# Pairwise bilinear embedding interactions feeding a three-layer MLP

A Trainium2 kernel in raw Bass, and a series of changes to it. Each change is traced through the code, then its result is given.

The kernel looks up 39 embeddings per sample, forms 741 pairwise bilinear products, and feeds them with dense features through a three-layer network. Eight of the nine smallest tables are read by one-hot matmuls, and the other 31 features are gathered by GpSimd DMAs, split into high and low parts and stacked. One list, `STEPS`, drives the scalar, vector and tensor engines: 95 chunks of two tiles go through the three-slot PSUM ring `t_ps`, are multiplied into the ring `prod`, and are summed into `z_ps` in 48 batches. The sync engine streams 14 weight pieces through `w_raw`, `w_parts`, the DRAM tensor `w_split` and `w_ring`. Counting semaphores order every handover between engines, and `e_stack_late` takes over the bytes of the early buffers once those are finished with.

## The inputs

The reference program's inputs, by name, type and shape:

~~~text
dense_ctx: float32 [512, 16]
ids: int32 [512, 39]
tbl_0: float32 [125000, 32]
tbl_1: float32 [1000, 32]
tbl_2: float32 [1250, 32]
tbl_3: float32 [1000, 32]
tbl_4: float32 [1250, 32]
tbl_5: float32 [1250, 32]
tbl_6: float32 [12500, 32]
tbl_7: float32 [1250, 32]
tbl_8: float32 [1250, 32]
tbl_9: float32 [125000, 32]
tbl_10: float32 [1250, 32]
tbl_11: float32 [12500, 32]
tbl_12: float32 [1250, 32]
tbl_13: float32 [12500, 32]
tbl_14: float32 [12500, 32]
tbl_15: float32 [125000, 32]
tbl_16: float32 [1250, 32]
tbl_17: float32 [1000, 32]
tbl_18: float32 [125000, 32]
tbl_19: float32 [125000, 32]
tbl_20: float32 [1250, 32]
tbl_21: float32 [1250, 32]
tbl_22: float32 [12500, 32]
tbl_23: float32 [1250, 32]
tbl_24: float32 [1000, 32]
tbl_25: float32 [12500, 32]
tbl_26: float32 [1000, 32]
tbl_27: float32 [12500, 32]
tbl_28: float32 [1000, 32]
tbl_29: float32 [125000, 32]
tbl_30: float32 [1000, 32]
tbl_31: float32 [12500, 32]
tbl_32: float32 [1250, 32]
tbl_33: float32 [1250, 32]
tbl_34: float32 [1000, 32]
tbl_35: float32 [1250, 32]
tbl_36: float32 [12500, 32]
tbl_37: float32 [12500, 32]
tbl_38: float32 [1000, 32]
W_top1: float32 [757, 512]
b_top1: float32 [512]
W_top2: float32 [512, 256]
b_top2: float32 [256]
W_top3: float32 [256, 1]
L0_rec_w: float32 [32, 741, 32]
~~~

## The kernel

This version passes the check below.

~~~python
import concourse.bass as bass
from concourse import mybir
from contextlib import ExitStack
F = 39
D = 32
B = 512
P = 128
BT = B // P
Q = P // D
NBLK = (F + Q - 1) // Q
ROWS = [125000, 1000, 1250, 1000, 1250, 1250, 12500, 1250, 1250, 125000, 1250, 12500, 1250, 12500, 12500, 125000, 1250,
        1000, 125000, 125000, 1250, 1250, 12500, 1250, 1000, 12500, 1000, 12500, 1000, 125000, 1000, 12500, 1250, 1250,
        1000, 1250, 12500, 12500, 1000]
KH = 125
NHOT = 2
HOT = sorted(range(F), key=lambda f: ROWS[f])[:Q * NHOT]
ORDER = HOT + [f for f in range(F) if f not in HOT]
J = [max(ROWS[ORDER[Q * n + q]] for q in range(Q)) // KH for n in range(NHOT)]
JMAX = max(J)
NPAIR = F * (F - 1) // 2
DENSE = 16
H1, H2 = 512, 256
def pair_index(i, j):
    return i * F - i * (i + 1) // 2 + (j - i - 1)
def plan():
    chunks = []
    for f in range(F):
        n = f // Q
        cross = [(m, [(f, tuple(range(Q)))]) for m in range(n)]
        for m in range(0, n - 1, 2):
            chunks.append((f, cross[m:m + 2]))
        if n % 2:
            if f % 2:
                chunks.append((f, [(n - 1, [(f - 1, tuple(range(Q)))]), cross[n - 1]]))
            elif f == F - 1:
                chunks.append((f, [cross[n - 1], (n, [(Q * n + 1, (0,)), (Q * n + 2, (1,)), (Q * n, (2,))])]))
        if f % Q == Q - 1:
            a = Q * n
            chunks.append((f, [(n, [(a + 1, (0, 2, 3))]), (n, [(a + 2, (0,)), (a, (3,)), (a + 3, (2,))])]))
    return chunks
CHUNKS = plan()
TILES = [t for _, tiles in CHUNKS for t in tiles]
PARTS = [(m, f, qs) for m, parts in TILES for f, qs in parts]
NT, NW = len(TILES), len(PARTS)
FIRST_TILE = [sum(len(t) for _, t in CHUNKS[:k]) for k in range(len(CHUNKS) + 1)]
FIRST_PART = [sum(len(p) for _, t in CHUNKS[:k] for _, p in t) for k in range(len(CHUNKS) + 1)]
PIECE = 16
NPIECE = (NW + PIECE - 1) // PIECE
WC = PIECE * P // Q
ROWS_T = P // Q
KT = (NT + ROWS_T - 1) // ROWS_T
NBATCH = (NT + Q - 1) // Q
TBUF, WRING, EHL, NAT = 3, 3, 3, 3
PRODS = 7
FLUSH = (3, 5)
def z_row(t, q):
    return t // ROWS_T, D * (t % Q) + Q * ((t % ROWS_T) // Q) + q
def batch_of(t):
    return t // Q
def last_chunk_of(batch):
    last = min(Q * batch + Q, NT) - 1
    return next(k for k in range(len(CHUNKS)) if FIRST_TILE[k + 1] > last)
def steps():
    out = [("table", 0), ("weights", 0)]
    piece = NHOT
    for n in range(NHOT):
        stacks = [("feature", Q * (n - 1) + q) for q in range(Q)] if n else []
        if n + 1 < NHOT:
            out += [("table", n + 1), ("weights", n + 1)]
        for j in range(J[n]):
            if stacks and j % 2 == 0:
                out.append(stacks.pop(0))
            out.append(("slice", n, j))
            if piece < NPIECE and (n or j >= W_FROM):
                out.append(("weights", piece))
                piece += 1
        out += stacks + [("picked", n)]
    out += [("weights", i) for i in range(piece, NPIECE)]
    layer1 = [(done, (use, m)) for use, done in enumerate(FLUSH) for m in range(H1 // P)]
    next_layer1 = 0
    first_use = [next((k for k, c in enumerate(CHUNKS) if any(g == f for _, p in c[1] for g, _ in p)), len(CHUNKS))
                 for f in range(F)]
    need = [min(first_use[f:]) for f in range(F)]
    split, stack = Q * NHOT, Q * (NHOT - 1)
    def stacked():
        nonlocal stack
        out.append(("feature", stack))
        stack += 1
        if stack > Q * NHOT and (stack % Q == 0 or stack == F):
            out.append(("block", (stack - 1) // Q))
    for k in range(len(CHUNKS)):
        while split < F and need[split] <= k + AHEAD_SPLIT:
            if split - stack >= EHL - 1:
                stacked()
            else:
                out.append(("split", split))
                split += 1
        while stack < F and need[stack] <= k + AHEAD_STACK:
            stacked()
        out.append(("chunk", k))
        if layer1 and k >= max(last_chunk_of(layer1[0][0] * ROWS_T // Q - 1) + 5, next_layer1):
            out.append(("layer1", *layer1.pop(0)[1]))
            next_layer1 = k + LAYER1_GAP
    for _, unit in layer1:
        out.append(("layer1", *unit))
    return out
LAYER1_GAP = 3
W_FROM = 2
WBUF = 4
AHEAD_SPLIT = 5
AHEAD_STACK = 2
STEPS = steps()
SPARE = [s for s in STEPS if s[0] in ("feature", "block", "layer1")]
USE = {s: n for n, s in enumerate(SPARE)}
def tower(nc, dense_t, ids_t, tables, hot_ids, hot_rows, pick_c, w_dense, w1_z, w1_dense, b1_t, w2_t, b2_t, w3_t, ident_c, select_c, out):
    fp32 = mybir.dt.float32
    fp32r = mybir.dt.float32r
    bf16 = mybir.dt.bfloat16
    fp16 = mybir.dt.float16
    int32 = mybir.dt.int32
    ALU = mybir.AluOpType
    ACT = mybir.ActivationFunctionType
    w_split = nc.dram_tensor("w_split", (NPIECE, 2, P, WC), fp32, kind="Internal").ap()
    ctx = ExitStack()
    with ctx:
        def sb(name, shape, dt=fp32):
            return ctx.enter_context(nc.sbuf_tensor(name, shape, dt))
        def sem(name):
            return ctx.enter_context(nc.semaphore(name))
        ids = sb("ids_sb", [P, (F - Q * NHOT) * BT], mybir.dt.int32)
        e_nat = sb("e_nat", [P, NAT, BT, Q, D])
        e_parts = sb("e_parts", [P, EHL, BT, 2, 2, D], fp32r)
        e_stack_hot = sb("e_stack_hot", [P, Q * NHOT, B], fp32r)
        e_blk = sb("e_blk", [P, NBLK, B])
        w_ring = sb("w_ring", [P, WRING, PIECE, P], fp32r)
        prod = sb("prod", [P, PRODS, 2, B])
        z = sb("z", [P, KT, B])
        w1 = sb("w1", [P, KT, H1])
        w1d = sb("w1d", [DENSE, H1])
        dense = sb("dense", [DENSE, B])
        w2 = sb("w2", [P, H1 // P, H2])
        w3 = sb("w3", [P, H2 // P])
        b1 = sb("b1", [P, H1 // P])
        b2 = sb("b2", [P, H2 // P])
        h1 = sb("h1", [P, H1 // P, B])
        h2 = prod[:, 0]
        y = prod[0:1, 1, 0, :]
        ident = sb("ident", [P, P])
        select = sb("select", [P, 2 * D - Q])
        ident_r = sb("ident_r", [P, P], fp32r)
        with ExitStack() as early:
            def early_sb(name, shape, dt):
                return early.enter_context(nc.sbuf_tensor(name, shape, dt))
            w_raw = early_sb("w_raw", [P, WBUF, WC], fp32)
            w_parts = early_sb("w_parts", [P, WBUF, 2, WC], fp32r)
            table = early_sb("table", [KH, NHOT, Q, JMAX, D], fp32)
            table_parts = early_sb("table_parts", [KH, 2, 3, Q, JMAX, D], bf16)
            hot_ids_16 = early_sb("hot_ids_16", [KH, 2, Q * B], fp16)
            row_of = early_sb("row_of", [KH, NHOT * JMAX], fp32)
            pick_in = early_sb("pick_in", [P, 2, P], fp32)
            pick = early_sb("pick", [P, 2, P], fp32r)
            e_high_t = early_sb("e_high_t", [P, B], fp32r)
            e_low_t = early_sb("e_low_t", [P, B], fp32r)
        e_stack_late = sb("e_stack_late", [P, F - Q * NHOT, B], fp32r)
        hot_ids_in = [a[0:KH, 0:Q, :].rearrange("p a b -> p (a b)").bitcast(int32) for a in (h1, w1)]
        onehot = z[0:KH].rearrange("p a b -> p (a b)").bitcast(bf16).rearrange("p (a b) -> p a b", a=KT // 2)
        def e_stack(f):
            return e_stack_hot[:, f, :] if f < Q * NHOT else e_stack_late[:, f - Q * NHOT, :]
        t_ps = [ctx.enter_context(nc.psum_tensor(f"t_ps{i}", [P, 2, B], fp32)) for i in range(TBUF)]
        z_ps = ctx.enter_context(nc.psum_tensor("z_ps", [P, B], fp32))
        spare = ctx.enter_context(nc.psum_tensor("spare", [P, B], fp32))
        h1_ps = [t_ps[m // 2][:, m % 2, :] for m in range(H1 // P)]
        h2_ps = [t_ps[2][:, m, :] for m in range(H2 // P)]
        y_ps = z_ps[0:1, :]
        ids_in = sem("ids_in")
        consts_in = sem("consts_in")
        top_in = sem("top_in")
        table_in = [sem(f"table_in{n}") for n in range(NHOT)]
        hot_ids_arrived = [sem(f"hot_ids_arrived{n}") for n in range(2)]
        pick_ready = sem("pick_ready")
        table_high = sem("table_high")
        table_rest = sem("table_rest")
        table_mid = sem("table_mid")
        table_low = sem("table_low")
        hot_ids_ready = sem("hot_ids_ready")
        onehot_ready = sem("onehot_ready")
        onehot_used = sem("onehot_used")
        picked_out = sem("picked_out")
        hot_high = sem("hot_high")
        hot_low = sem("hot_low")
        gathered = [sem(f"gathered{f}") for f in range(F)]
        pad_zeroed = sem("pad_zeroed")
        e_high = sem("e_high")
        e_low = sem("e_low")
        spare_filled = sem("spare_filled")
        spare_out = sem("spare_out")
        w_raw_in = [sem(f"w_raw_in{i}") for i in range(WBUF)]
        w_high = sem("w_high")
        w_low = sem("w_low")
        w_saved = [sem(f"w_saved{i}") for i in range(WBUF)]
        w_loaded = [sem(f"w_loaded{i}") for i in range(WRING)]
        t_ready = sem("t_ready")
        prod_ready = sem("prod_ready")
        summed = sem("summed")
        z_out = sem("z_out")
        h1_sum = sem("h1_sum")
        h1_added = sem("h1_added")
        h1_ready = sem("h1_ready")
        h2_sum = sem("h2_sum")
        h2_ready = sem("h2_ready")
        y_sum = sem("y_sum")
        y_ready = sem("y_ready")
        y_stored = sem("y_stored")
        def rows_twice(f):
            rows = e_nat[:, f // Q % NAT, :, f % Q, :]
            return bass.AP(rows.tensor, rows.offset, [rows.ap[0], rows.ap[1], [0, 2], rows.ap[2]])
        block = ctx.enter_context(nc.Block())
        @block.gpsimd
        def _(pool):
            nc.gpsimd.memset(e_blk[P - D:P, NBLK - 1, :], 0.0).then_inc(pad_zeroed, 1)
            pool.wait_ge(ids_in, 16)
            def gather(f):
                if f % Q == 0 and f // Q >= NAT + NHOT:
                    pool.wait_ge(spare_filled, USE["block", f // Q - NAT] + 1)
                for bt in range(BT):
                    at = (f - Q * NHOT) * BT + bt
                    pool.indirect_dma_start(
                        out=e_nat[:, f // Q % NAT, bt, f % Q, :], out_offset=None, in_=tables[ORDER[f]],
                        in_offset=bass.IndirectOffsetOnAxis(ap=ids[:, at:at + 1], axis=0),
                    ).then_inc(gathered[f], 16)
            for f in range(Q * NHOT, F):
                gather(f)
        @block.sync
        def _(sp):
            def raw(i):
                sp.dma_start(w_raw[:, i % WBUF, :], w_dense[i]).then_inc(w_raw_in[i % WBUF], 16)
            def load(i):
                sp.wait_ge(w_saved[i % WBUF], 16 * (i // WBUF + 1))
                if i >= WRING:
                    last = PIECE * (i - WRING + 1)
                    sp.wait_ge(t_ready, next(k for k in range(len(CHUNKS)) if FIRST_PART[k + 1] >= last) + 1)
                for s in range(2):
                    piece = w_split[i, s]
                    twice = bass.AP(piece.tensor, piece.offset, [[0, 2], [Q * WC, D], [1, Q * WC]])
                    sp.dma_start(w_ring[2 * D * s:2 * D * (s + 1), i % WRING].bitcast(fp32).rearrange("p a b -> p (a b)"),
                                 twice).then_inc(w_loaded[i % WRING], 16)
            def hot(n):
                if n >= 2:
                    sp.wait_ge(hot_ids_ready, n - 1)
                every = hot_ids[n]
                every = bass.AP(every.tensor, every.offset, [[0, KH], [1, Q * B]])
                sp.dma_start(hot_ids_in[n % 2], every).then_inc(hot_ids_arrived[n % 2], 16)
                for q in range(Q):
                    rows = tables[ORDER[Q * n + q]].rearrange("(p j) x -> p j x", p=KH)
                    sp.dma_start(table[:, n, q, 0:rows.shape[1], :], rows).then_inc(table_in[n], 16)
            sp.dma_start(ids[:], ids_t).then_inc(ids_in, 16)
            hot(0)
            raw(0)
            sp.dma_start(row_of[:], hot_rows).then_inc(consts_in, 16)
            sp.dma_start(pick_in[:], pick_c).then_inc(consts_in, 16)
            sp.dma_start(ident[:], ident_c).then_inc(consts_in, 16)
            sp.dma_start(select[:], select_c).then_inc(consts_in, 16)
            for n in range(1, NHOT):
                hot(n)
            for i in range(1, WBUF):
                raw(i)
            for i in range(NPIECE):
                sp.wait_ge(w_high, i + 1)
                sp.wait_ge(w_low, i + 1)
                sp.dma_start(w_split[i].rearrange("s p x -> p s x"),
                             w_parts[:, i % WBUF].bitcast(fp32)).then_inc(w_saved[i % WBUF], 16)
                if i + WBUF < NPIECE:
                    raw(i + WBUF)
                if 1 <= i <= WRING:
                    load(i - 1)
            sp.wait_ge(hot_ids_ready, NHOT)
            for tile, source in ((w1, w1_z), (w1d, w1_dense), (dense, dense_t), (w2, w2_t), (w3, w3_t), (b1, b1_t),
                                 (b2, b2_t)):
                sp.dma_start(tile[:], source).then_inc(top_in, 16)
            for i in range(WRING, NPIECE):
                load(i)
            sp.wait_ge(y_ready, 1)
            sp.dma_start(out.rearrange("b o -> o b"), y).then_inc(y_stored, 16)
            sp.wait_ge(y_stored, 16)
        @block.scalar
        def _(act):
            z_taken = 0
            top_waited = False
            def take_z():
                nonlocal z_taken
                last = min(ROWS_T // Q * (z_taken + 1), NBATCH)
                act.wait_ge(summed, last)
                nc.scalar.copy(z[:, z_taken, :], z_ps[:]).then_inc(z_out, 1)
                z_taken += 1
            for step in STEPS:
                if step[0] == "weights":
                    i = step[1]
                    act.wait_ge(w_raw_in[i % WBUF], 16 * (i // WBUF + 1))
                    if i >= WBUF:
                        act.wait_ge(w_saved[i % WBUF], 16 * (i // WBUF))
                    nc.scalar.copy(w_parts[:, i % WBUF, 0, :], w_raw[:, i % WBUF, :]).then_inc(w_high, 1)
                elif step[0] == "split":
                    f = step[1]
                    act.wait_ge(gathered[f], 16 * BT)
                    if f >= Q * NHOT + EHL:
                        act.wait_ge(spare_filled, USE["feature", f - EHL] + 1)
                    nc.scalar.copy(e_parts[:, f % EHL, :, :, 0, :], rows_twice(f)).then_inc(e_high, 1)
                elif step[0] == "feature":
                    f = step[1]
                    if f == Q * NHOT:
                        for i in range(WBUF):
                            act.wait_ge(w_saved[i], 16 * len(range(i, NPIECE, WBUF)))
                    act.wait_ge(spare_filled, USE[step] + 1)
                    nc.scalar.copy(e_stack(f), spare[:]).then_inc(spare_out, 1)
                elif step[0] == "table":
                    n = step[1]
                    act.wait_ge(table_in[n], 16 * Q)
                    if n >= 2:
                        act.wait_ge(onehot_used, sum(J[:n - 1]))
                    part = [table_parts[:, n % 2, i, :, 0:J[n], :] for i in range(3)]
                    nc.scalar.copy(part[0], table[:, n, :, 0:J[n], :]).then_inc(table_high, 1)
                    act.wait_ge(table_rest, n + 1)
                    nc.scalar.copy(part[1], table[:, n, :, 0:J[n], :]).then_inc(table_mid, 1)
                elif step[0] == "picked":
                    n = step[1]
                    act.wait_ge(onehot_used, sum(J[:n + 1]))
                    nc.scalar.copy(e_blk[:, n, :], z_ps[:]).then_inc(picked_out, 1)
                    act.wait_ge(picked_out, n + 1)
                    if n:
                        act.wait_ge(spare_filled, USE["feature", Q * n - 1] + 1)
                    nc.scalar.copy(e_high_t[:], e_blk[:, n, :]).then_inc(hot_high, 1)
                elif step[0] == "block":
                    n = step[1]
                    rows = min(F - Q * n, Q) * D
                    act.wait_ge(spare_filled, USE[step] + 1)
                    nc.scalar.copy(e_blk[0:rows, n, :], spare[0:rows, :]).then_inc(spare_out, 1)
                elif step[0] == "layer1" and step[1] == 0:
                    m = step[2]
                    if not top_waited:
                        act.wait_ge(top_in, 16 * 7)
                        top_waited = True
                    act.wait_ge(spare_filled, USE[step] + 1)
                    nc.scalar.activation(h1[:, m, :], spare[:], ACT.Identity, bias=b1[:, m:m + 1]).then_inc(spare_out, 1)
                elif step[0] == "chunk":
                    if z_taken < KT - 1 and step[1] >= last_chunk_of(ROWS_T // Q * (z_taken + 1) - 1) + 3:
                        take_z()
            while z_taken < KT:
                take_z()
            for m in range(H1 // P):
                act.wait_ge(h1_added, m + 1)
                nc.scalar.activation(h1[:, m, :], h1[:, m, :], ACT.Relu).then_inc(h1_ready, 1)
            for m in range(H2 // P):
                act.wait_ge(h2_sum, m + 1)
                nc.scalar.activation(h2[:, m, :], h2_ps[m], ACT.Relu, bias=b2[:, m:m + 1]).then_inc(h2_ready, 1)
            act.wait_ge(y_sum, 1)
            nc.scalar.copy(y, y_ps).then_inc(y_ready, 1)
        @block.vector
        def _(dve):
            dve.wait_ge(pad_zeroed, 1)
            dve.wait_ge(consts_in, 16 * 4)
            nc.vector.tensor_copy(ident_r[:], ident[:])
            nc.vector.tensor_copy(pick[:], pick_in[:]).then_inc(pick_ready, 1)
            for step in STEPS:
                if step[0] == "table":
                    n = step[1]
                    dve.wait_ge(hot_ids_arrived[n % 2], 16 * (n // 2 + 1))
                    nc.vector.tensor_copy(hot_ids_16[:, n % 2, :], hot_ids_in[n % 2]).then_inc(hot_ids_ready, 1)
                    part = [table_parts[:, n % 2, i, :, 0:J[n], :] for i in range(3)]
                    rest = table[:, n, :, 0:J[n], :]
                    dve.wait_ge(table_high, n + 1)
                    nc.vector.tensor_tensor(rest, rest, part[0], ALU.subtract).then_inc(table_rest, 1)
                    dve.wait_ge(table_mid, n + 1)
                    nc.vector.tensor_tensor(part[2], rest, part[1], ALU.subtract).then_inc(table_low, 1)
                elif step[0] == "slice":
                    n, j = step[1:]
                    dve.wait_ge(hot_ids_ready, n + 1)
                    at = sum(J[:n]) + j
                    if at >= KT // 2:
                        dve.wait_ge(onehot_used, at - KT // 2 + 1)
                    nc.vector.tensor_scalar(onehot[:, at % (KT // 2), :], hot_ids_16[:, n % 2, :],
                                            row_of[:, n * JMAX + j:n * JMAX + j + 1], None,
                                            ALU.is_equal).then_inc(onehot_ready, 1)
                elif step[0] == "picked":
                    n = step[1]
                    dve.wait_ge(hot_high, n + 1)
                    nc.vector.tensor_tensor(e_low_t[:], e_blk[:, n, :], e_high_t[:].bitcast(fp32),
                                            ALU.subtract).then_inc(hot_low, 1)
                elif step[0] == "weights":
                    i = step[1]
                    dve.wait_ge(w_high, i + 1)
                    nc.vector.tensor_tensor(w_parts[:, i % WBUF, 1, :], w_raw[:, i % WBUF, :],
                                            w_parts[:, i % WBUF, 0, :].bitcast(fp32), ALU.subtract).then_inc(w_low, 1)
                elif step[0] == "split":
                    f = step[1]
                    dve.wait_ge(e_high, f - Q * NHOT + 1)
                    nc.vector.tensor_tensor(e_parts[:, f % EHL, :, :, 1, :], rows_twice(f),
                                            e_parts[:, f % EHL, :, :, 0, :].bitcast(fp32), ALU.subtract).then_inc(e_low, 1)
                elif step[0] == "chunk":
                    k = step[1]
                    tiles = CHUNKS[k][1]
                    first, n = tiles[0][0], len(tiles)
                    by = e_blk[:, first:first + 2, :]
                    if tiles[-1][0] == first:
                        by = e_blk[:, first:first + 1, :].to_broadcast([P, n, B])
                    dve.wait_ge(t_ready, k + 1)
                    if tiles[-1][0] < NHOT:
                        dve.wait_ge(picked_out, tiles[-1][0] + 1)
                    else:
                        dve.wait_ge(spare_out, USE["block", tiles[-1][0]] + 1)
                    if k >= PRODS:
                        dve.wait_ge(summed, batch_of(FIRST_TILE[k - PRODS + 1] - 1) + 1)
                    nc.vector.tensor_tensor(prod[:, k % PRODS, 0:n, :], t_ps[k % TBUF][:, 0:n, :], by,
                                            ALU.mult).then_inc(prod_ready, 1)
                elif step[0] == "layer1" and step[1] == 1:
                    m = step[2]
                    dve.wait_ge(spare_filled, USE[step] + 1)
                    nc.vector.tensor_tensor(h1[:, m, :], spare[:], h1[:, m, :], ALU.add).then_inc(spare_out, 1)
            for m in range(H1 // P):
                dve.wait_ge(h1_sum, m + 1)
                nc.vector.tensor_tensor(h1[:, m, :], h1_ps[m], h1[:, m, :], ALU.add).then_inc(h1_added, 1)
        @block.tensor
        def _(pe):
            batches = 0
            def sums(upto):
                nonlocal batches
                while batches < NBATCH and last_chunk_of(batches) < upto:
                    b = batches
                    pe.wait_ge(prod_ready, last_chunk_of(b) + 1)
                    per = ROWS_T // Q
                    if b == 0:
                        pe.wait_ge(picked_out, NHOT)
                    elif b % per == 0:
                        pe.wait_ge(z_out, b // per)
                    for t in range(Q * b, min(Q * b + Q, NT)):
                        k = next(k for k in range(len(CHUNKS)) if FIRST_TILE[k + 1] > t)
                        g, at = t % Q, Q * (b % per)
                        last = nc.tensor.matmul(z_ps[D * g:D * (g + 1), :], select[:, D - Q - at:2 * D - Q - at],
                                                prod[:, k % PRODS, t - FIRST_TILE[k], :],
                                                start=(b % per == 0), stop=(b % per == per - 1 or t + Q >= NT))
                    last.then_inc(summed, 1)
                    batches += 1
            def spare_free(step):
                if USE[step]:
                    pe.wait_ge(spare_out, USE[step])
            stacks = 0
            pe.wait_ge(pick_ready, 1)
            top_waited = False
            for step in STEPS:
                if step[0] == "slice":
                    n, j = step[1:]
                    pe.wait_ge(table_low, n + 1)
                    if n and j == 0:
                        pe.wait_ge(picked_out, n)
                    at = sum(J[:n]) + j
                    pe.wait_ge(onehot_ready, at + 1)
                    for i in range(3):
                        for q in range(Q):
                            last = nc.tensor.matmul(z_ps[D * q:D * (q + 1), :], table_parts[:, n % 2, i, q, j, :],
                                                    onehot[:, at % (KT // 2), q * B:(q + 1) * B],
                                                    start=(j == 0 and i == 0), stop=(j == J[n] - 1 and i == 2))
                    last.then_inc(onehot_used, 1)
                elif step[0] == "feature" and step[1] < Q * NHOT:
                    f = step[1]
                    pe.wait_ge(hot_low, f // Q + 1)
                    spare_free(step)
                    rows = slice(D * (f % Q), D * (f % Q + 1))
                    nc.tensor.matmul(spare[:], pick[rows, 0, :], e_high_t[rows, :], start=True, stop=False)
                    nc.tensor.matmul(spare[:], pick[rows, 1, :], e_low_t[rows, :], start=False,
                                     stop=True).then_inc(spare_filled, 1)
                elif step[0] == "feature":
                    f = step[1]
                    pe.wait_ge(e_low, f - Q * NHOT + 1)
                    spare_free(step)
                    for bt in range(BT):
                        parts = e_parts[:, f % EHL, bt].rearrange("p r s x -> p (r s x)")
                        last = nc.tensor.matmul(spare[:, bt * P:(bt + 1) * P], parts, ident_r[:], start=True, stop=True)
                    last.then_inc(spare_filled, 1)
                elif step[0] == "block":
                    n = step[1]
                    fs = min(F - Q * n, Q)
                    spare_free(step)
                    for bt in range(BT):
                        last = nc.tensor.transpose(spare[0:fs * D, bt * P:(bt + 1) * P],
                                                   e_nat[:, n % NAT, bt, 0:fs, :].rearrange("p f x -> p (f x)"), ident[:])
                    last.then_inc(spare_filled, 1)
                elif step[0] == "layer1":
                    use, m = step[1:]
                    cols = slice(m * P, (m + 1) * P)
                    if not top_waited:
                        pe.wait_ge(top_in, 16 * 7)
                        top_waited = True
                    spare_free(step)
                    pe.wait_ge(z_out, FLUSH[use])
                    kts = range(FLUSH[use - 1] if use else 0, FLUSH[use])
                    if use == 0:
                        nc.tensor.matmul(spare[:], w1d[:, cols], dense[:], start=True, stop=False)
                    for kt in kts:
                        last = nc.tensor.matmul(spare[:], w1[:, kt, cols], z[:, kt, :],
                                                start=(use > 0 and kt == kts[0]), stop=(kt == kts[-1]))
                    last.then_inc(spare_filled, 1)
                elif step[0] == "chunk":
                    k = step[1]
                    sums(k - TBUF + 1)
                    if k >= TBUF:
                        pe.wait_ge(prod_ready, k - TBUF + 1)
                    part = FIRST_PART[k]
                    for n, (m, parts) in enumerate(CHUNKS[k][1]):
                        for at, (f, qs) in enumerate(parts):
                            i = part // PIECE
                            if part % PIECE == 0:
                                pe.wait_ge(w_loaded[i % WRING], 32 * (i // WRING + 1))
                            if USE["feature", f] + 1 > stacks:
                                stacks = USE["feature", f] + 1
                                pe.wait_ge(spare_out, stacks)
                            last = nc.tensor.matmul(t_ps[k % TBUF][:, n, :], w_ring[:, i % WRING, part % PIECE, :],
                                                    e_stack(f), start=(at == 0), stop=(at == len(parts) - 1))
                            part += 1
                    last.then_inc(t_ready, 1)
            sums(len(CHUNKS))
            pe.wait_ge(z_out, KT)
            for m in range(H1 // P):
                for kt in range(FLUSH[-1], KT):
                    last = nc.tensor.matmul(h1_ps[m], w1[:, kt, m * P:(m + 1) * P], z[:, kt, :],
                                            start=(kt == FLUSH[-1]), stop=(kt == KT - 1))
                last.then_inc(h1_sum, 1)
            for kt in range(H1 // P):
                pe.wait_ge(h1_ready, kt + 1)
                for m in range(H2 // P):
                    last = nc.tensor.matmul(h2_ps[m], w2[:, kt, m * P:(m + 1) * P], h1[:, kt, :],
                                            start=(kt == 0), stop=(kt == H1 // P - 1))
                    if kt == H1 // P - 1:
                        last.then_inc(h2_sum, 1)
            for m in range(H2 // P):
                pe.wait_ge(h2_ready, m + 1)
                last = nc.tensor.matmul(y_ps, w3[:, m:m + 1], h2[:, m, :], start=(m == 0), stop=(m == H2 // P - 1))
            last.then_inc(y_sum, 1)
def lay_out(inputs):
    import numpy as np
    def array(name):
        return np.ascontiguousarray(inputs[name])
    arrays = {f"tbl_{f}": array(f"tbl_{f}") for f in range(F)}
    ids = array("ids")[:, ORDER]
    arrays["hot_ids"] = np.ascontiguousarray(ids.T[:Q * NHOT].reshape(NHOT, Q * B))
    arrays["ids"] = np.ascontiguousarray(ids.reshape(BT, P, F).transpose(1, 2, 0)[:, Q * NHOT:].reshape(P, -1))
    arrays["dense"] = np.ascontiguousarray(array("dense_ctx").T)
    w = array("L0_rec_w")
    parts = np.zeros((D, NPIECE * PIECE, Q, D), w.dtype)
    for n, (m, f, qs) in enumerate(PARTS):
        for q in qs:
            a, b = ORDER[f], ORDER[Q * m + q]
            parts[:, n, q, :] = w[:, pair_index(b, a), :] if b < a else w[:, pair_index(a, b), :].T
    arrays["w"] = np.ascontiguousarray(parts.reshape(D, NPIECE, Q * WC).transpose(1, 0, 2).reshape(NPIECE, P, WC))
    w1 = array("W_top1")
    w1_z = np.zeros((P, KT, H1), w1.dtype)
    for t, (m, parts_) in enumerate(TILES):
        kt = z_row(t, 0)[0]
        for f, qs in parts_:
            for q in qs:
                a, b = ORDER[f], ORDER[Q * m + q]
                w1_z[z_row(t, q)[1], kt] = w1[pair_index(min(a, b), max(a, b))]
    arrays["w1_z"] = w1_z
    arrays["w1_dense"] = np.ascontiguousarray(w1[NPAIR:])
    arrays["b1"] = np.ascontiguousarray(array("b_top1").reshape(H1 // P, P).T)
    arrays["w2"] = np.ascontiguousarray(array("W_top2").reshape(H1 // P, P, H2).transpose(1, 0, 2))
    arrays["b2"] = np.ascontiguousarray(array("b_top2").reshape(H2 // P, P).T)
    arrays["w3"] = np.ascontiguousarray(array("W_top3").reshape(H2 // P, P).T)
    arrays["ident"] = np.eye(P, dtype=np.float32)
    select = np.zeros((P, 2 * D - Q), np.float32)
    for q in range(Q):
        select[D * q:D * (q + 1), D - Q + q] = 1.0
    arrays["select"] = select
    row_of = np.zeros((KH, NHOT, JMAX), np.float32)
    for n in range(NHOT):
        row_of[:, n, :J[n]] = np.arange(KH * J[n]).reshape(KH, J[n])
    arrays["hot_rows"] = row_of.reshape(KH, NHOT * JMAX)
    pick = np.zeros((Q, D, 2, 2, 2, D), np.float32)
    for s in range(2):
        for x in range(D):
            pick[:, x, s, :, s, x] = 1.0
    arrays["pick"] = pick.reshape(P, 2, P)
    return arrays
def kernel(**inputs):
    import concourse.bacc as _bacc
    from concourse import mybir as _mybir
    from concourse.bass_utils import run_bass_kernel_spmd as _run
    nc = _bacc.Bacc("TRN2", target_bir_lowering=False, num_devices=1)
    arrays = {f"in_{name}": a for name, a in lay_out(inputs).items()}
    aps = {name: nc.dram_tensor(name, a.shape, _mybir.dt.from_np(a.dtype), kind="ExternalInput").ap()
           for name, a in arrays.items()}
    out = nc.dram_tensor("out_y", (B, 1), _mybir.dt.float32, kind="ExternalOutput").ap()
    tower(nc, aps["in_dense"], aps["in_ids"], [aps[f"in_tbl_{f}"] for f in range(F)],
          aps["in_hot_ids"], aps["in_hot_rows"], aps["in_pick"], aps["in_w"], aps["in_w1_z"],
          aps["in_w1_dense"], aps["in_b1"], aps["in_w2"], aps["in_b2"], aps["in_w3"], aps["in_ident"],
          aps["in_select"], out)
    r = _run(nc, [arrays], core_ids=[0])
    return r.results[0]["out_y"]
~~~

## The check

Each version is built for the chip and then run in the instruction-level simulator with its race detector on. The run must end, and the outputs must be finite and agree with the reference within bounds. A version can fail by a data race (a PSUM bank conflict among them), a semaphore race, a deadlock, NaN or inf, wrong values, a read of memory that it has not written, or a refusal by the build. The simulator fills memory that was never written with NaN and refuses most reads of bytes that still belong to an earlier tile.

## Change 1, to the kernel above

~~~diff
--- before.py
+++ after.py
@@ -51,8 +51,8 @@
 KT = (NT + ROWS_T - 1) // ROWS_T
 NBATCH = (NT + Q - 1) // Q
 TBUF, WRING, EHL, NAT = 3, 3, 3, 3
-PRODS = 7
-FLUSH = (3, 5)
+PRODS = 5
+FLUSH = (2, 4, 5)
 def z_row(t, q):
     return t // ROWS_T, D * (t % Q) + Q * ((t % ROWS_T) // Q) + q
 def batch_of(t):
@@ -61,21 +61,20 @@
     last = min(Q * batch + Q, NT) - 1
     return next(k for k in range(len(CHUNKS)) if FIRST_TILE[k + 1] > last)
 def steps():
-    out = [("table", 0), ("weights", 0)]
-    piece = NHOT
+    out = [("table", 0)]
+    piece = 0
     for n in range(NHOT):
         stacks = [("feature", Q * (n - 1) + q) for q in range(Q)] if n else []
-        if n + 1 < NHOT:
-            out += [("table", n + 1), ("weights", n + 1)]
         for j in range(J[n]):
             if stacks and j % 2 == 0:
                 out.append(stacks.pop(0))
             out.append(("slice", n, j))
-            if piece < NPIECE and (n or j >= W_FROM):
+            if n + 1 < NHOT and j == 3:
+                out.append(("table", n + 1))
+            if j % W_SLICES == W_SLICES - 1:
                 out.append(("weights", piece))
                 piece += 1
         out += stacks + [("picked", n)]
-    out += [("weights", i) for i in range(piece, NPIECE)]
     layer1 = [(done, (use, m)) for use, done in enumerate(FLUSH) for m in range(H1 // P)]
     next_layer1 = 0
     first_use = [next((k for k, c in enumerate(CHUNKS) if any(g == f for _, p in c[1] for g, _ in p)), len(CHUNKS))
@@ -97,6 +96,9 @@
                 split += 1
         while stack < F and need[stack] <= k + AHEAD_STACK:
             stacked()
+        if piece < NPIECE and k % W_CHUNKS == 0:
+            out.append(("weights", piece))
+            piece += 1
         out.append(("chunk", k))
         if layer1 and k >= max(last_chunk_of(layer1[0][0] * ROWS_T // Q - 1) + 5, next_layer1):
             out.append(("layer1", *layer1.pop(0)[1]))
@@ -105,10 +107,12 @@
         out.append(("layer1", *unit))
     return out
 LAYER1_GAP = 3
-W_FROM = 2
-WBUF = 4
+W_SLICES = 4
+TOP_AT = 30
+W_CHUNKS = 2
+WBUF = 2
 AHEAD_SPLIT = 5
-AHEAD_STACK = 2
+AHEAD_STACK = 3
 STEPS = steps()
 SPARE = [s for s in STEPS if s[0] in ("feature", "block", "layer1")]
 USE = {s: n for n, s in enumerate(SPARE)}
@@ -132,6 +136,8 @@
         e_parts = sb("e_parts", [P, EHL, BT, 2, 2, D], fp32r)
         e_stack_hot = sb("e_stack_hot", [P, Q * NHOT, B], fp32r)
         e_blk = sb("e_blk", [P, NBLK, B])
+        w_raw = sb("w_raw", [P, WBUF, WC])
+        w_parts = sb("w_parts", [P, WBUF, 2, WC], fp32r)
         w_ring = sb("w_ring", [P, WRING, PIECE, P], fp32r)
         prod = sb("prod", [P, PRODS, 2, B])
         z = sb("z", [P, KT, B])
@@ -151,8 +157,6 @@
         with ExitStack() as early:
             def early_sb(name, shape, dt):
                 return early.enter_context(nc.sbuf_tensor(name, shape, dt))
-            w_raw = early_sb("w_raw", [P, WBUF, WC], fp32)
-            w_parts = early_sb("w_parts", [P, WBUF, 2, WC], fp32r)
             table = early_sb("table", [KH, NHOT, Q, JMAX, D], fp32)
             table_parts = early_sb("table_parts", [KH, 2, 3, Q, JMAX, D], bf16)
             hot_ids_16 = early_sb("hot_ids_16", [KH, 2, Q * B], fp16)
@@ -173,6 +177,7 @@
         h2_ps = [t_ps[2][:, m, :] for m in range(H2 // P)]
         y_ps = z_ps[0:1, :]
         ids_in = sem("ids_in")
+        row_of_in = sem("row_of_in")
         consts_in = sem("consts_in")
         top_in = sem("top_in")
         table_in = [sem(f"table_in{n}") for n in range(NHOT)]
@@ -245,8 +250,9 @@
                     sp.dma_start(w_ring[2 * D * s:2 * D * (s + 1), i % WRING].bitcast(fp32).rearrange("p a b -> p (a b)"),
                                  twice).then_inc(w_loaded[i % WRING], 16)
             def hot(n):
-                if n >= 2:
-                    sp.wait_ge(hot_ids_ready, n - 1)
+                for q in range(Q):
+                    rows = tables[ORDER[Q * n + q]].rearrange("(p j) x -> p j x", p=KH)
+                    sp.dma_start(table[:, n, q, 0:rows.shape[1], :], rows).then_inc(table_in[n], 16)
                 every = hot_ids[n]
                 every = bass.AP(every.tensor, every.offset, [[0, KH], [1, Q * B]])
                 sp.dma_start(hot_ids_in[n % 2], every).then_inc(hot_ids_arrived[n % 2], 16)
@@ -357,9 +363,6 @@
         @block.vector
         def _(dve):
             dve.wait_ge(pad_zeroed, 1)
-            dve.wait_ge(consts_in, 16 * 4)
-            nc.vector.tensor_copy(ident_r[:], ident[:])
-            nc.vector.tensor_copy(pick[:], pick_in[:]).then_inc(pick_ready, 1)
             for step in STEPS:
                 if step[0] == "table":
                     n = step[1]
@@ -373,6 +376,8 @@
                     nc.vector.tensor_tensor(part[2], rest, part[1], ALU.subtract).then_inc(table_low, 1)
                 elif step[0] == "slice":
                     n, j = step[1:]
+                    if (n, j) == (0, 0):
+                        dve.wait_ge(row_of_in, 16)
                     dve.wait_ge(hot_ids_ready, n + 1)
                     at = sum(J[:n]) + j
                     if at >= KT // 2:
~~~

The change reschedules the weight and table steps, resizes several buffers, splits layer 1 into three `FLUSH` groups, and revises constant loading around a new semaphore `row_of_in`. Two things are to be checked: whether every wait on `row_of_in` and `pick_ready` is matched by an increment that reaches it, and whether each `layer1` step of the third group has an engine that adds `spare` into `h1` and increments `spare_out`.

`row_of_in` is declared and awaited at slice `(0, 0)`, but the load of `row_of` still increments `consts_in`. The only increment of `pick_ready` is deleted, while the tensor engine still opens with `pe.wait_ge(pick_ready, 1)`. `FLUSH = (2, 4, 5)` creates `layer1` uses 0, 1 and 2; the scalar engine drains use 0, the vector engine `step[1] == 1`, and nobody drains use 2. These faults would stall the run, but a stall shows only when nothing else can proceed.

The sync engine waits for nothing before `hot(0)`. The diff puts `Q` = 4 table loads at the head of `hot` and leaves the original four after the `hot_ids_in[n % 2]` load. Each `table[:, 0, q, 0:8, :]` is therefore written by two DMAs with no wait between them, and issue on one queue does not order their writes. This data race occurs among the first DMAs, before any stall matters.

A chip is exposed too: the scalar engine accepts `table_in[0]` at 64 of 128, and a late second load can overwrite the residual that the vector engine stores in `table`.

Verdict: it fails with a data race.

Result: the version failed with a data race.

~~~text
RaceCondition: Single-core race (core 0)
WRITE(table) without proper synchronization with prior op WRITE(table) that updates table_in0 to 16, but this WRITE only waited on table_in0 >= 0. Both are SDMA packets (numbered per (queue, engine) ring, over the whole run, in the order their producers registered them): prior is packets on HWDGE queue of SP (qSPDynamicHW) engines 0,1,2,3,4 (#1 on engine 0); current is packets on HWDGE queue of SP (qSPDynamicHW) engines 0,1,2,3,4 (#6 on engine 0): same ring (engine 0), but no packet from #1 up to (not including) #6 carries DMB or WB, and a bit on the later packet itself orders nothing before i [cut]
[cut]
~~~

## Change 2, to the kernel above

~~~diff
--- before.py
+++ after.py
@@ -382,6 +382,10 @@
                                             ALU.is_equal).then_inc(onehot_ready, 1)
                 elif step[0] == "picked":
                     n = step[1]
+                    if n == 0:
+                        dve.wait_ge(consts_in, 16 * 3)
+                        nc.vector.tensor_copy(ident_r[:], ident[:])
+                        nc.vector.tensor_copy(pick[:], pick_in[:]).then_inc(pick_ready, 1)
                     dve.wait_ge(hot_high, n + 1)
                     nc.vector.tensor_tensor(e_low_t[:], e_blk[:, n, :], e_high_t[:].bitcast(fp32),
                                             ALU.subtract).then_inc(hot_low, 1)
@@ -411,7 +415,7 @@
                         dve.wait_ge(summed, batch_of(FIRST_TILE[k - PRODS + 1] - 1) + 1)
                     nc.vector.tensor_tensor(prod[:, k % PRODS, 0:n, :], t_ps[k % TBUF][:, 0:n, :], by,
                                             ALU.mult).then_inc(prod_ready, 1)
-                elif step[0] == "layer1" and step[1] == 1:
+                elif step[0] == "layer1" and step[1] > 0:
                     m = step[2]
                     dve.wait_ge(spare_filled, USE[step] + 1)
                     nc.vector.tensor_tensor(h1[:, m, :], spare[:], h1[:, m, :], ALU.add).then_inc(spare_out, 1)
~~~

The change adds a `consts_in` wait and copies into `ident_r` and `pick` at the vector engine's first `picked` step, and widens its `layer1` test to `step[1] > 0`. Two things are to be checked: whether every tensor-engine read of `pick` and `ident_r` is ordered after the last write to them, and whether `ident` and `pick_in` have fully landed when the added copies read them.

The vector engine now writes `ident_r` and `pick` twice: before its step loop, and again at `("picked", 0)`. `pick_ready` counts to 2, and its one wait, `pe.wait_ge(pick_ready, 1)`, is met by the first write. The tensor engine reads `pick` only in features 0 to 7, each behind `pe.wait_ge(hot_low, f // Q + 1)`. `hot_low` first rises on the subtract after the second copies, and the Trainium skill's page "PSUM — Partial Sum Buffer" calls VectorE's queue strict FIFO. `ident_r` is read from feature 8 on, behind `e_low`, which `split` steps raise after both `picked` steps. Every read follows the second write.

Four DMAs add 16 each to `consts_in`. A count of 48 alone would not say which three landed, but the vector engine has already passed `16 * 4` before its loop, so `ident` and `pick_in` are complete. The bytes of `pick_in` go to `e_stack_late` from feature 8 on, behind `e_low`.

With `FLUSH = (3, 5)` the use is 0 or 1, so `step[1] > 0` selects the same steps as `step[1] == 1`.

Verdict: it passes the check.

Result: the version passed the check.

## Change 3, to the kernel above

~~~diff
--- before.py
+++ after.py
@@ -443,7 +443,6 @@
                 if USE[step]:
                     pe.wait_ge(spare_out, USE[step])
             stacks = 0
-            pe.wait_ge(pick_ready, 1)
             top_waited = False
             for step in STEPS:
                 if step[0] == "slice":
@@ -461,6 +460,8 @@
                     last.then_inc(onehot_used, 1)
                 elif step[0] == "feature" and step[1] < Q * NHOT:
                     f = step[1]
+                    if f == 0:
+                        pe.wait_ge(pick_ready, 1)
                     pe.wait_ge(hot_low, f // Q + 1)
                     spare_free(step)
                     rows = slice(D * (f % Q), D * (f % Q + 1))
~~~

The change moves the tensor engine's wait on `pick_ready` from before the step loop to the `feature` step with `f == 0`. Two things are to be checked: whether the `slice` matmuls that now precede the wait read only data covered by `table_low` and `onehot_ready`, and whether every tensor-engine read of `pick`, `ident_r`, `ident` and `select` comes after the moved wait.

The steps before `("feature", 0)` hold the eight slices of table 0, each with 3 × 4 matmuls reading `table_parts` and `onehot`. The scalar engine writes part 0 and raises `table_high`; the vector engine waits for it and raises `table_rest`; the scalar engine writes part 1 and raises `table_mid`; the vector engine waits for that, writes part 2 and raises `table_low`. So `pe.wait_ge(table_low, n + 1)` covers all three parts, and `pe.wait_ge(onehot_ready, at + 1)` covers the one-hot slot. Neither `pick` nor `ident_r` is an operand here.

`("feature", 0)` occurs once, just before slice `(1, 0)`, and is the first step that reads `pick`. Features 1 to 7 read `pick`, features from 8 on read `ident_r`, blocks read `ident`, and `sums` reads `select`; all come later in the tensor engine's program. The vector engine raises `pick_ready` on its `pick` copy, after `consts_in` at 64 and after the `ident_r` copy in its strict FIFO. One wait covers all four tensors. The increment precedes the vector loop and depends on no tensor instruction, so the wait is always met.

Verdict: it passes the check.

Result: the version passed the check.
